# A change to a kernel

A Trainium2 kernel in raw Bass. Each change is traced through the code before it is run; then its result is given, and at the end why.

## The inputs

The reference program's inputs, by name, type and shape:

~~~text
x: float32 [6250, 256]
src: int32 [100000]
dst: int32 [100000]
L0_gnn_W_self: float32 [256, 256]
L0_gnn_W_neigh: float32 [256, 256]
L0_gnn_b: float32 [256]
L0_ffn_gamma: float32 [256]
L0_ffn_beta: float32 [256]
L0_ffn_Wr: float32 [256, 8]
L0_ffn_br: float32 [8]
L0_ffn_W1: float32 [8, 256, 512]
L0_ffn_b1: float32 [8, 512]
L0_ffn_W2: float32 [8, 512, 256]
L0_ffn_b2: float32 [8, 256]
~~~

## The kernel

This version passes the check below. Parts that the changes do not touch are left out, as marked.

~~~python
from contextlib import ExitStack
import concourse.bass as bass
from concourse import mybir
P = 128
F32 = mybir.dt.float32
I32 = mybir.dt.int32
ALU = mybir.AluOpType
ACT = mybir.ActivationFunctionType
AX = mybir.AxisListType
EPS = 1e-5
GT = 4
# ... lines 12 to 17 stand in the diff
    NB = NP // P
    NT = src.shape[1]
    NG = NT // GT
    NI = NG // GS
    DK = D // P
    NE, _, H = w1.shape
    HK = H // P
    R = D + 2
    NJ = (2 * NP + NE * (P - 1)) // P
# ... lines 27 to 33 stand in the diff
        def sem(name):
            return ctx.enter_context(nc.semaphore(name))
        bank = [ctx.enter_context(nc.psum_tensor(f"bank{i}", [P, 512], F32)) for i in range(8)]
        res = sb("res", [P, NB, D])
        w2_sb = res[:, :, :].rearrange("p b d -> p (b d)")[:, 0:HK * NE * D].rearrange("p (k e d) -> p k e d", k=HK, e=NE)
# ... lines 39 to 43 left out
        agg = sb("agg", [P, NB + 1, R])
        ring = sb("ring", [P, GS * GT, R])
        pool_a = ring[:, :, :].rearrange("p a r -> p (a r)")
        onehot = sb("onehot", [P, GS, GT, P])
        onehot_flat = onehot[:, :, :, :].rearrange("p a b c -> p (a b c)")
# ... lines 49 to 53 left out
        gb_sb = sb("gb_sb", [P, 2, DK])
        ident = sb("ident", [P, P])
        upper = sb("upper", [P, P])
        ones = sb("ones", [P, P])
        zrow = sb("zrow", [P, 1, R])
# ... lines 59 to 69 stand in the diff
        in_first = sb("in_first", [P, NG])
        base_f = in_first[0:1, :]
        in_second = sb("in_second", [P, NG])
        n_missed = sb("n_missed", [P, 2])
        missed_i = sb("missed_i", [1, 1], I32)
        stats = sb("stats", [P, NB, 6])
        mv = sb("mv", [P, NB, 2])
        rstd = sb("rstd", [P, NB])
        nmr = sb("nmr", [P, NB])
        stage = [sb("stage", [P, D]), onehot_flat[:, 2 * D:3 * D]]
        stage_t = [onehot_flat[:, s * D:(s + 1) * D].rearrange("p (k t) -> p k t", k=DK) for s in range(2)]
        stage_f = sb("stage_f", [P, DK, P])
# ... lines 82 to 89 left out
        both, total = be(missed, 0), be(missed, 1)
        incl = sb("incl", [P, NB, NE])
        stats_flat = stats[:, :, :].rearrange("p b s -> p (b s)")
        v1 = stats_flat[:, 2 * NB:3 * NB]
        v2 = sb("v2", [P, NB])
        i1 = stats_flat[:, 3 * NB:4 * NB]
        p1 = sb("p1", [P, NB])
# ... lines 97 to 118 stand in the diff
        x_in = [sem(f"x_in{c}") for c in range(LC_N)]
        w2_in = sem("w2_in")
        w1_in = sem("w1_in")
        b2_in = sem("b2_in")
        consts = sem("consts")
        zeroed = sem("zeroed")
        agg_zero = sem("agg_zero")
        ring_ones = sem("ring_ones")
        var_ready = sem("var_ready")
        root_ready = sem("root_ready")
# ... lines 129 to 135 stand in the diff
        miss_bc = sem("miss_bc")
        miss_ready = sem("miss_ready")
        idx_ready = sem("idx_ready")
        gathered = [sem(f"gathered{q}") for q in range(GS)]
        hot_ready = sem("hot_ready")
        summed = [sem(f"summed{q}") for q in range(GS)]
        added = [sem(f"added{q}") for q in range(GS)]
        f_staged = sem("f_staged")
        f_turned = sem("f_turned")
        f_copied = sem("f_copied")
        f_product = sem("f_product")
# ... lines 147 to 150 left out
        m_sum = sem("m_sum")
# ... lines 152 to 154 left out
        n_turned = [sem(f"n_turned{s}") for s in range(2)]
        n_copied = [sem(f"n_copied{s}") for s in range(2)]
        n_product = [sem(f"n_product{s}") for s in range(2)]
        x1_ready = [sem(f"x1_ready{s}") for s in range(2)]
        st1_ready = sem("st1_ready")
        z_ready = sem("z_ready")
        st2_ready = sem("st2_ready")
        xn_ready = sem("xn_ready")
# ... lines 163 to 176 stand in the diff
        xt_ready = sem("xt_ready")
        h_done = sem("h_done")
        h_biased = sem("h_biased")
# ... lines 180 to 183 left out
        y_ready = sem("y_ready")
        y_free = sem("y_free")
        y_biased = sem("y_biased")
        y_added = sem("y_added")
        chain = sem("chain")
        gate = sem("gate")
        gate_pe = sem("gate_pe")
        gate_act = sem("gate_act")
        block = ctx.enter_context(nc.Block())
# ... lines 193 to 199 stand in the diff
            for c in range(LC_N):
                s = slice(c * LC, (c + 1) * LC)
                sp.dma_start(res[:, s, :], x_v[:, s, :]).then_inc(x_in[c], 16)
            sp.dma_start(src_sb[:, :], src).then_inc(src_in, 16)
            sp.dma_start(ws_sb[:, :, :], w_self.rearrange("(k p) n -> p k n", p=P)).then_inc(small_in, 16)
            sp.dma_start(wn_sb[:, :, :], w_neigh.rearrange("(k p) n -> p k n", p=P)).then_inc(small_in, 16)
            sp.dma_start(bg_sb[:, :], b_gnn).then_inc(small_in, 16)
            sp.dma_start(wr_sb[:, :, :], w_r.rearrange("(k p) n -> p k n", p=P)).then_inc(small_in, 16)
            sp.dma_start(br_sb[:, :], b_r.broadcast_to([P, NE])).then_inc(small_in, 16)
            sp.dma_start(gb_sb[:, 0, :], gamma).then_inc(small_in, 16)
            sp.dma_start(gb_sb[:, 1, :], beta).then_inc(small_in, 16)
            for c in range(LC_N):
# ... lines 212 to 222 stand in the diff
                sp.dma_start(w1_sb[:, k, :, :], w1[:, k * P:(k + 1) * P, :].rearrange("e p h -> p e h")).then_inc(w1_in, 16)
            sp.dma_start(b1_sb, b1.broadcast_to([P, NE * H]).rearrange("p (e h) -> p e h", e=NE)).then_inc(w1_in, 16)
            sp.wait_ge(deg_ready, 1)
            sp.dma_start(b2_sb, b2.broadcast_to([P, NE * D]).rearrange("p (e d) -> p e d", e=NE)).then_inc(b2_in, 16)
            sp.dma_start(out[NP:NP + P, :], zrow[:, 0, 0:D]).then_inc(x1_out, 16)
            sp.wait_ge(st1_ready, NB + 1)
            for c in range(LC_N):
                s = slice(c * LC, (c + 1) * LC)
                sp.dma_start(out_v[:, s, :], res[:, s, :]).then_inc(x1_out, 16)
            sp.wait_ge(z_ready, NB)
# ... lines 233 to 268 stand in the diff
                    pool.wait_ge(idx_ready, GS * i + q + 1)
                    pool.wait_ge(summed[q], i + 1)
                    pool.sem_inc(gate, 1)
                    for t in range(GT):
                        pool.indirect_dma_start(ring[:, q * GT + t, 0:D], None, table,
                                                bass.IndirectOffsetOnAxis(idx[:, q, t:t + 1], 0)).then_inc(gathered[q], 16)
            pool.wait_ge(miss_ready, 1)
            n_miss = pool.value_load(missed_i[0:1, 0:1], min_val=0, max_val=NT * P)
            for q in range(GS):
                pool.wait_ge(summed[q], NI + 1)
            with pool.If(n_miss > 0):
                with pool.Fori(0, NT) as t:
                    pool.wait_ge(m_sum, NB * t + 1)
                    pool.tensor_copy(idx[:, 0, 0:1], src_sb[:, bass.ds(t, 1)]).then_inc(m_idx, 1)
                    pool.wait_ge(m_idx, t + 1)
# ... lines 284 to 329 stand in the diff
                act.wait_ge(stats_ready, c + 1)
                for b in range(c * LC, (c + 1) * LC):
                    act.activation(feat[:, b, :], res[:, b, :], ACT.Identity, bias=nmr[:, b:b + 1],
                                   scale=rstd[:, b:b + 1]).then_inc(feat_ready, 1)
            act.wait_ge(feat_ready, NB)
            act.wait_ge(src_in, 16)
            with act.Fori(0, NI) as i:
                for q in range(GS):
                    act.wait_ge(summed[q], i + 1)
                    act.copy(idx[:, q, :], src_sb[:, bass.ds(i * GS * GT + q * GT, GT)]).then_inc(idx_ready, 1)
# ... lines 340 to 349 stand in the diff
                act.wait_ge(n_turned[s], n + 1)
                act.activation(stage[s][:, :], agg[:, bass.ds(b, 1), 0:D], ACT.Copy, scale=rstd[:, bass.ds(b, 1)]).then_inc(n_staged[s], 1)
            def mean_turned(n, s):
                act.wait_ge(n_turned[s], n + 2)
                act.wait_ge(n_product[s], n + 1)
                act.copy(stage_t[s], bank[s][:, 0:D].rearrange("p (k t) -> p k t", k=DK)).then_inc(n_copied[s], 1)
# ... lines 356 to 362 left out
            root(0, NB, LC_N + 1)
            act.wait_ge(st1_ready, NB + 1)
            with act.Fori(0, NB) as b:
                act.activation(agg[:, bass.ds(b, 1), 0:D], res[:, bass.ds(b, 1), :], ACT.Identity,
# ... lines 367 to 378 stand in the diff
            def hidden_turned(j):
                act.wait_ge(gt_done, j + 1)
                if not isinstance(j, int) or j > 0:
                    act.wait_ge(y_done, j)
                act.copy(ht, bank[2][:, :].rearrange("p (k t) -> p k t", k=HK)).then_inc(ht_ready, 1)
            gelu(0)
            hidden_turned(0)
            with act.Fori(1, NJ) as j:
                gelu(j)
# ... lines 388 to 394 stand in the diff
            pe.matmul(bank[6][:, 0:NG], ones[0:1, :], base_f, start=True, stop=True).then_inc(base_bc, 1)
            pe.wait_ge(miss_sum, 1)
            pe.matmul(bank[7][0:1, 0:1], n_missed[:, 0:1], ones[:, 0:1], start=True, stop=True).then_inc(miss_bc, 1)
            pe.wait_ge(small_in, 16 * 7)
            pe.wait_ge(ring_ones, 1)
            def turn(to, block):
                for k in range(DK):
                    last = pe.transpose(to[:, k * P:(k + 1) * P], block[:, k * P:(k + 1) * P], ident[:, :])
                return last
            with pe.Fori(0, NI) as i:
                for q in range(GS):
                    pe.wait_ge(hot_ready, GS * i + q + 1)
                    pe.wait_ge(gathered[q], 16 * GT * (i + 1))
                    pe.wait_ge(added[q], i + 1)
                    for t in range(GT):
                        last = pe.matmul(bank[q][:, 0:D + 1], onehot[:, q, t, :], ring[:, q * GT + t, 0:D + 1],
# ... lines 411 to 424 left out
            with pe.If(n_miss > 0):
                with pe.Fori(0, NT) as t:
                    pe.wait_ge(m_gathered, 16 * (t + 1))
                    pe.sem_inc(gate_pe, 1)
                    with pe.Fori(0, NB) as w:
                        pe.wait_ge(m_hot, NB * t + w + 1)
                        pe.wait_ge(m_add, NB * t + w + 1)
                        pe.matmul(bank[0][:, 0:D + 1], onehot[:, 0, 0, :], ring[:, 0, 0:D + 1],
                                  start=True, stop=True).then_inc(m_sum, 1)
# ... lines 434 to 442 stand in the diff
                                     start=(k == 0), stop=(k == DK - 1))
                last.then_inc(done[s], 1)
            for turns, products in (((n_staged, n_copied, n_turned), (n_copied, x1_ready, wn_sb, D, n_product)),
                                    ((r_staged, r_copied, r_turned), (r_copied, logit_ready, wr_sb, NE, r_product))):
# ... lines 447 to 450 left out
                    turn_block(i + 1, 0, *turns)
                    product(i, 1, *products)
                product(NB // 2, 0, *products)
# ... lines 454 to 460 stand in the diff
            def expert_of(j):
                return pe.value_load(expert_i[0:1, bass.ds(j, 1)], min_val=0, max_val=NE - 1)
            def turn_rows(j, n, s):
                pe.wait_ge(row_in[s], 16 * (n + 1))
# ... lines 465 to 472 stand in the diff
                for k in range(DK):
                    last = pe.matmul(bank[1][:, :], xt[s][:, k, :], w1_sb[:, k, bass.ds(e, 1), :], start=(k == 0), stop=(k == DK - 1))
                last.then_inc(h_done, 1)
            def turn_hidden(j):
                pe.wait_ge(gelu_done, j + 1)
                if not isinstance(j, int) or j > 0:
                    pe.wait_ge(ht_ready, j)
# ... lines 480 to 502 stand in the diff
                for s in range(XS):
# ... lines 504 to 514 stand in the diff
                dve.sem_inc(s, 1)
            links = [0]
            def link(ins):
                links[0] += 1
                ins.then_inc(chain, 1)
                dve.wait_ge(chain, links[0])
# ... lines 521 to 528 left out
            for c in range(LC_N):
                dve.wait_ge(x_in[c], 16)
                for b in range(c * LC, (c + 1) * LC):
                    last = dve.bn_stats(stats[:, b, :], res[:, b, :])
                link(last)
                for b in range(c * LC, (c + 1) * LC):
                    last = dve.bn_aggr(mv[:, b, :], stats[:, b, :])
                link(last)
                scale_and_shift(c * LC, (c + 1) * LC, c + 1).then_inc(stats_ready, 1)
            dve.wait_ge(base_bc, 1)
            dve.wait_ge(consts, 7)
            link(dve.tensor_copy(base_i[:, :], bank[6][:, 0:NG]))
            by_group = inside[:, :].rearrange("p (g t) -> p g t", t=GT)
# ... lines 542 to 559 stand in the diff
            link(dve.tensor_scalar(in_first[:, :], in_second[:, :], -1.0, 1.0, ALU.mult, ALU.add))
            dve.wait_ge(miss_bc, 1)
            dve.tensor_copy(missed_i[:, :], bank[7][0:1, 0:1]).then_inc(miss_ready, 1)
            dve.wait_ge(agg_zero, 1)
# ... lines 564 to 570 stand in the diff
                blk = dve.value_load(block_i[0:1, bass.ds(g, 1)], min_val=0, max_val=NB - 1)
                dve.wait_ge(summed[q], i + 2)
                if q:
                    dve.wait_ge(added[q - 1], i + 2)
                else:
                    dve.wait_ge(added[GS - 1], i + 1)
                for n, mask in ((0, in_first), (1, in_second)):
                    a = agg[:, bass.ds(blk + n, 1), 0:D + 1].rearrange("p o d -> p (o d)")
# ... lines 579 to 589 stand in the diff
                dve.tensor_tensor(r, r, bank[5][:, 0:D], ALU.add).then_inc(res_added, 1)
            n_miss = dve.value_load(missed_i[0:1, 0:1], min_val=0, max_val=NT * P)
            dve.wait_ge(added[GS - 1], NI + 1)
            with dve.If(n_miss > 0):
                with dve.Fori(0, NT) as t:
                    with dve.Fori(0, NB) as w:
                        dve.wait_ge(m_sum, NB * t + w + 1)
# ... lines 597 to 619 left out
            for b in range(NB):
                last = dve.bn_aggr(mv[:, b, :], stats[:, b, :])
            link(last)
            scale_and_shift(0, NB, LC_N + 1).then_inc(st1_ready, 1)
            with dve.Fori(0, NB) as b:
                dve.wait_ge(z_ready, b + 1)
                dve.bn_stats(stats[:, bass.ds(b, 1), :].rearrange("p o d -> p (o d)"),
                             agg[:, bass.ds(b, 1), 0:D].rearrange("p o d -> p (o d)")).then_inc(st2_ready, 1)
            dve.wait_ge(st2_ready, NB)
            for b in range(NB):
# ... lines 630 to 652 stand in the diff
            def over_e(t):
                return t.unsqueeze(2).broadcast_to([P, NB, NE])
            iota_e = iota[:, 0:NE].unsqueeze(1).broadcast_to([P, NB, NE])
# ... lines 656 to 666 left out
            link(dve.tensor_tensor(both, choice1, choice2, ALU.add))
            dve.tensor_tensor(v2[:, :], v2[:, :], v1, ALU.subtract).then_inc(chosen, 1)
            dve.wait_ge(chosen, 2)
            dve.tensor_scalar(v1, p2[:, :], 1.0, None, ALU.add).then_inc(chosen, 1)
# ... lines 671 to 676 stand in the diff
            for e in range(NE):
                last = dve.tensor_tensor_scan(incl[:, :, e], ones_b, total[:, :, e], 0.0, ALU.mult, ALU.add)
            link(last)
            link(dve.tensor_scalar(tiles_i[:, :], incl[:, NB - 1, :], float(P - 1), None, ALU.add))
# ... lines 681 to 685 left out
            link(dve.tensor_tensor(work, work, bank[6][:, 0:BE].rearrange("p (b e) -> p b e", e=NE), ALU.add))
            link(dve.scalar_tensor_tensor(out=work, in0=offset[:, :].unsqueeze(1).broadcast_to([P, NB, NE]), scalar=float(P),
                                          in1=work, op0=ALU.mult, op1=ALU.add))
            for k, choice in ((0, choice1), (1, choice2)):
# ... lines 690 to 704 stand in the diff
                return dve.value_load(expert_i[0:1, bass.ds(j, 1)], min_val=0, max_val=NE - 1)
            def rows_turned(j, s):
                dve.wait_ge(t_done, j + 1)
                for k in range(DK):
                    last = dve.tensor_scalar(xt[s][:, k, :], bank[0][:, k * P:(k + 1) * P], gb_sb[:, 0, k:k + 1],
                                             gb_sb[:, 1, k:k + 1], ALU.mult, ALU.add)
# ... lines 711 to 741 stand in the diff
                dve_step(j, j % XS)
            with dve.Fori(2, NJ // XS - 1) as i:
                for s in range(XS):
# ... lines 745 to 753 stand in the diff
    import concourse.bacc as bacc
    from concourse.bass_utils import run_bass_kernel_spmd
    n, d = x.shape
    lc = LC * P
# ... lines 758 to 782 left out
~~~

## The check

Each version is built for the chip and then run in the instruction-level simulator with its race detector on. The run must end, and the outputs must be finite and agree with the reference within bounds. A version can fail by a data race, a semaphore race, a deadlock, NaN or inf, wrong values, a read of memory that it has not written, or a refusal by the build. The simulator fills memory that was never written with NaN and refuses most reads of bytes that still belong to an earlier tile.

## Change 1, to the kernel above

~~~diff
--- before.py
+++ after.py
@@ -12,6 +12,7 @@
 GS = 4
 LC = 7
 XS = 3
+LM = 7
 LOWEST = -3.0e38
 def build(nc, x, src, dst, w_self, w_neigh, b_gnn, gamma, beta, w_r, b_r, w1, b1, w2, b2, out):
     NP, D = x.shape
@@ -27,7 +28,7 @@
     LC_N = NB // LC
     assert NB % LC == 0 and NG % GS == 0 and NI == NB and NJ % XS == 0 and NB * NE <= 512
     table = nc.dram_tensor("feature_table", [NP, D], F32, kind="Internal").ap()
-    slots = nc.dram_tensor("slot_rows", [NJ * P, R], F32, kind="Internal").ap()
+    rows_tab = nc.dram_tensor("expert_rows", [NP + P, R], F32, kind="Internal").ap()
     with ExitStack() as ctx:
         def sb(name, shape, dt=F32):
             return ctx.enter_context(nc.sbuf_tensor(name, shape, dt))
@@ -59,11 +60,13 @@
         iota = sb("iota", [P, P])
         iota_p = sb("iota_p", [P, 1])
         node_no = sb("node_no", [P, NB])
+        empty_no = sb("empty_no", [P, 1])
         src_sb = sb("src_sb", [P, NT], I32)
         idx = sb("idx", [P, GS, GT], I32)
         dst_i = sb("dst_i", [P, NT], I32)
         inside = sb("inside", [P, NT])
-        target = sb("target", [P, NT])
+        target_all = sb("target", [P, NT + GT])
+        target = target_all[:, 0:NT]
         missed = sb("missed", [P, NT])
         base_i = sb("base_i", [P, NG], I32)
         block_i = sb("block_i", [1, NG], I32)
@@ -97,22 +100,34 @@
         p2 = sb("p2", [P, NB])
         slot_f = stats_flat[:, 0:2 * NB].rearrange("p (k b) -> p k b", k=2)
         slot_i = sb("slot_i", [P, 2, NB], I32)
+        part_i = sb("part_i", [P, 2, NB], I32)
+        slot_row = stats_flat[:, 4 * NB:6 * NB]
+        slot_tile = in_second[:, 0:2 * NB]
+        signed_no = in_second[:, 2 * NB:4 * NB]
         tiles_i = sb("tiles_i", [P, NE], I32)
         tiles_f = sb("tiles_f", [P, NE])
         tiles_c = sb("tiles_c", [P, NE])
         offset = sb("offset", [P, NE])
         reach = onehot_flat[0:1, 0:NJ * NE].rearrange("p (j e) -> p j e", e=NE)
-        iota_j = sb("iota_j", [1, NJ])
         expert_f = in_first[0:1, 0:NJ]
+        hots = onehot_flat[:, 0:2 * LM * P].rearrange("p (s m c) -> p s m c", s=2, m=LM)
+        picks = pool_a[:, NE * D:NE * D + 2 * LM * NJ].rearrange("p (s m j) -> p s m j", s=2, m=LM)
+        of_slot = target[:, 0:NJ]
+        is_empty = target[:, NJ:2 * NJ]
+        of_choice = inside[:, 0:2 * NJ].rearrange("p (j k) -> p j k", k=2)
+        node_i = base_i[:, 0:NJ]
         b2_sb = pool_a[:, 0:NE * D].rearrange("p (e d) -> p e d", e=NE)
-        row = [agg[:, s, :] for s in range(XS)]
-        y_out = [agg[:, XS + s, 0:D] for s in range(XS)]
-        xt = [agg[:, 2 * XS + s, 0:D].rearrange("p (k t) -> p k t", k=DK) for s in range(XS)]
-        row_tail = [sb(f"row_tail{s}", [P, R - D]) for s in range(XS)]
+        behind = res[:, :, :].rearrange("p b d -> p (b d)")[:, HK * NE * D:]
+        row = [behind[:, s * R:(s + 1) * R] for s in range(XS)]
+        y_out = [behind[:, XS * R + s * D:XS * R + (s + 1) * D] for s in range(XS)]
+        xt = [behind[:, XS * (R + D) + s * D:XS * (R + D) + (s + 1) * D].rearrange("p (k t) -> p k t", k=DK) for s in range(XS)]
+        weight = [sb(f"weight{s}", [P, 2]) for s in range(XS)]
         row_id = [sb(f"row_id{s}", [P, 1], I32) for s in range(XS)]
+        add_id = [sb(f"add_id{s}", [P, 1], I32) for s in range(XS)]
         hid = pool_a[:, NE * D:NE * D + H]
         ht = pool_a[:, NE * D + H:NE * D + 2 * H].rearrange("p (k t) -> p k t", k=HK)
-        assert NE * D + 2 * H <= GS * GT * R and 3 * XS <= NB
+        assert NE * D + max(2 * H, 2 * LM * NJ) <= GS * GT * R and HK * NE * D + XS * (R + 2 * D) <= NB * D
+        assert 2 * NJ <= NT and (2 * NB) % (2 * LM) == 0 and NJ <= P
         small_in = sem("small_in")
         dst_in = sem("dst_in")
         src_in = sem("src_in")
@@ -129,7 +144,6 @@
         stats_ready = sem("stats_ready")
         feat_ready = sem("feat_ready")
         table_out = sem("table_out")
-        slots_zero = sem("slots_zero")
         base_ready = sem("base_ready")
         base_bc = sem("base_bc")
         miss_sum = sem("miss_sum")
@@ -163,14 +177,20 @@
         r_staged = [sem(f"r_staged{s}") for s in range(2)]
         r_turned = [sem(f"r_turned{s}") for s in range(2)]
         r_copied = [sem(f"r_copied{s}") for s in range(2)]
+        r_copied_act = [sem(f"r_copied_act{s}") for s in range(2)]
         r_product = [sem(f"r_product{s}") for s in range(2)]
         logit_ready = [sem(f"logit_ready{s}") for s in range(2)]
         x1_out = sem("x1_out")
         chosen = sem("chosen")
         counted = sem("counted")
-        plan_ready = sem("plan_ready")
-        scattered = sem("scattered")
-        p2_set = sem("p2_set")
+        rows_done = sem("rows_done")
+        rows_out = sem("rows_out")
+        picks_ready = [sem(f"picks_ready{s}") for s in range(2)]
+        picked = [sem(f"picked{s}") for s in range(2)]
+        lists_summed = sem("lists_summed")
+        lists_ready = sem("lists_ready")
+        id_set = sem("id_set")
+        weight_set = sem("weight_set")
         row_in = [sem(f"row_in{s}") for s in range(XS)]
         row_free = sem("row_free")
         t_done = sem("t_done")
@@ -193,7 +213,7 @@
         def rows(t):
             return t.rearrange("(b p) d -> p b d", p=P)
         x_v, table_v, out_v = rows(x), rows(table), rows(out[0:NP, :])
-        slots_v = slots.rearrange("(j p) r -> j p r", p=P)
+        rows_v = rows(rows_tab[0:NP, :])
         @block.sync
         def _(sp):
             sp.dma_start(dst_i[:, :], dst).then_inc(dst_in, 16)
@@ -212,11 +232,8 @@
                 s = slice(c * LC, (c + 1) * LC)
                 sp.wait_ge(feat_ready, (c + 1) * LC)
                 sp.dma_start(table_v[:, s, :], feat[:, s, :]).then_inc(table_out, 16)
-            sp.wait_ge(zeroed, 3)
-            NZ = NJ // 7
-            for c in range(7):
-                sp.dma_start(slots.rearrange("(c j p) r -> c p j r", p=P, c=7)[c],
-                             zrow[:, :, :].broadcast_to([P, NZ, R])).then_inc(slots_zero, 16)
+            sp.wait_ge(zeroed, 1)
+            sp.dma_start(rows_tab[NP:NP + P, :], zrow[:, 0, :]).then_inc(rows_out, 16)
             sp.wait_ge(f_staged, NB)
             sp.wait_ge(table_out, 16 * LC_N)
             for k in range(DK):
@@ -233,36 +250,26 @@
             sp.wait_ge(x1_out, 16 * (LC_N + 1))
             for k in range(HK):
                 sp.dma_start(w2_sb[:, k, :, :], w2[:, k * P:(k + 1) * P, :].rearrange("e p d -> p e d")).then_inc(w2_in, 16)
-            sp.wait_ge(scattered, 2 * 16 * NB)
-            def load_row(j, s):
-                sp.dma_start(row[s], slots_v[bass.ds(j, 1), :, :].rearrange("o p r -> (o p) r")).then_inc(row_in[s], 16)
-            for s in range(XS):
-                load_row(s, s)
-            with sp.Fori(1, NJ // XS) as i:
-                for s in range(XS):
-                    sp.wait_ge(row_free, XS * i + s - XS + 1)
-                    load_row(XS * i + s, s)
-            for s in range(XS):
-                sp.wait_ge(row_in[s], 16 * (NJ // XS))
-            sp.wait_ge(y_added, 16 * NJ)
+            sp.wait_ge(rows_done, 1)
+            for c in range(LC_N):
+                s = slice(c * LC, (c + 1) * LC)
+                sp.dma_start(rows_v[:, s, :], agg[:, s, :]).then_inc(rows_out, 16)
+            sp.wait_ge(rows_out, 16 * (LC_N + 1))
         @block.gpsimd
         def _(pool):
             pool.memset(ones[:, :], 1.0).then_inc(consts, 1)
             pool.iota(iota[:, :], [[1, P]], base=0, channel_multiplier=0, allow_small_or_imprecise_dtypes=True).then_inc(consts, 1)
             pool.iota(iota_p[:, :], [[0, 1]], base=0, channel_multiplier=1, allow_small_or_imprecise_dtypes=True).then_inc(consts, 1)
-            pool.iota(node_no[:, :], [[P, NB]], base=0, channel_multiplier=1, allow_small_or_imprecise_dtypes=True).then_inc(consts, 1)
-            pool.iota(iota_j[:, :], [[1, NJ]], base=0, channel_multiplier=0, allow_small_or_imprecise_dtypes=True).then_inc(consts, 1)
+            pool.iota(node_no[:, :], [[P, NB]], base=1, channel_multiplier=1, allow_small_or_imprecise_dtypes=True).then_inc(consts, 1)
+            pool.iota(empty_no[:, :], [[0, 1]], base=NP + 1, channel_multiplier=1, allow_small_or_imprecise_dtypes=True).then_inc(consts, 1)
             pool.wait_ge(consts, 1)
             pool.affine_select(out=ident[:, :], in_=ones[:, :], compare_op=ALU.is_equal, fill=0.0,
                                base=0, pattern=[[-1, P]], channel_multiplier=1).then_inc(consts, 1)
             pool.affine_select(out=upper[:, :], in_=ones[:, :], compare_op=ALU.is_gt, fill=0.0,
                                base=0, pattern=[[1, P]], channel_multiplier=-1).then_inc(consts, 1)
-            pool.memset(zrow[:, :, 0:D + 1], 0.0).then_inc(zeroed, 1)
-            pool.iota(zrow[:, 0, D + 1:R], [[0, 1]], base=NP, channel_multiplier=1, allow_small_or_imprecise_dtypes=True).then_inc(zeroed, 1)
+            pool.memset(zrow[:, :, :], 0.0).then_inc(zeroed, 1)
             pool.memset(ring[:, :, D:D + 1], 1.0).then_inc(ring_ones, 1)
             pool.memset(agg[:, :, :], 0.0).then_inc(agg_zero, 1)
-            pool.wait_ge(agg_zero, 1)
-            pool.sem_inc(zeroed, 1)
             pool.wait_ge(table_out, 16 * LC_N)
             with pool.Fori(0, NI) as i:
                 for q in range(GS):
@@ -284,46 +291,52 @@
                     pool.sem_inc(gate, 1)
                     pool.indirect_dma_start(ring[:, 0, 0:D], None, table,
                                             bass.IndirectOffsetOnAxis(idx[:, 0, 0:1], 0)).then_inc(m_gathered, 16)
-            def staged(b, n, s):
-                pool.wait_ge(xn_ready, b + 1)
-                pool.wait_ge(r_turned[s], n + 1)
+            def copy_id(to, j, n):
+                pool.tensor_copy(to[:, :], node_i[:, bass.ds(j, 1)]).then_inc(id_set, 1)
+                pool.wait_ge(id_set, n)
                 pool.sem_inc(gate, 1)
-                pool.tensor_copy(stage[s][:, :], agg[:, bass.ds(b, 1), 0:D].rearrange("p o d -> p (o d)")).then_inc(r_staged[s], 1)
-            staged(0, 0, 0)
-            with pool.Fori(0, NB // 2) as i:
-                staged(2 * i + 1, i, 1)
-                staged(2 * i + 2, i + 1, 0)
-            pool.wait_ge(plan_ready, 1)
-            pool.wait_ge(slots_zero, 16 * 7)
-            for k in range(2):
-                if k == 1:
-                    pool.wait_ge(p2_set, 1)
-                for b in range(NB):
-                    pool.indirect_dma_start(slots, bass.IndirectOffsetOnAxis(slot_i[:, k, b:b + 1], 0),
-                                            agg[:, b, :], None).then_inc(scattered, 16)
-            pool.wait_ge(x1_out, 16 * (LC_N + 1))
-            def add_rows(j, s):
+            def gather_rows(j, s, n):
+                copy_id(row_id[s], j, n)
+                pool.indirect_dma_start(row[s], None, rows_tab, bass.IndirectOffsetOnAxis(row_id[s][:, :], 0)).then_inc(row_in[s], 16)
+            def add_rows(j, s, n):
+                copy_id(add_id[s], j, n)
                 pool.wait_ge(y_ready, j + 1)
                 pool.sem_inc(gate, 1)
-                pool.indirect_dma_start(out, bass.IndirectOffsetOnAxis(row_id[s][:, :], 0),
+                pool.indirect_dma_start(out, bass.IndirectOffsetOnAxis(add_id[s][:, :], 0),
                                         y_out[s], None, compute_op=ALU.add).then_inc(y_added, 16)
             def added_before(j):
                 pool.wait_ge(y_added, 16 * j)
                 pool.sem_inc(y_free, 1)
-            add_rows(0, 0)
-            for j in range(1, XS):
+            def pool_step(j, s, first=False):
+                if not first:
+                    added_before(j)
+                add_rows(j, s, 2 * j + XS + 2)
+                pool.wait_ge(row_free, j + 2)
+                gather_rows(j + XS + 1, (s + 1) % XS, 2 * j + XS + 3)
+            pool.wait_ge(lists_ready, 1)
+            pool.wait_ge(rows_out, 16 * (LC_N + 1))
+            pool.wait_ge(x1_out, 16 * (LC_N + 1))
+            for j in range(XS):
+                gather_rows(j, j, j + 1)
+            pool.wait_ge(row_free, 1)
+            gather_rows(XS, 0, XS + 1)
+            for j in range(XS):
+                pool_step(j, j, first=(j == 0))
+            with pool.Fori(1, NJ // XS - 2) as i:
+                for s in range(XS):
+                    pool_step(XS * i + s, s)
+            for j in range(NJ - 2 * XS, NJ - XS - 1):
+                pool_step(j, j % XS)
+            for j in range(NJ - XS - 1, NJ):
                 added_before(j)
-                add_rows(j, j)
-            with pool.Fori(1, NJ // XS) as i:
-                for s in range(XS):
-                    added_before(XS * i + s)
-                    add_rows(XS * i + s, s)
+                add_rows(j, j % XS, NJ + 1 + j)
+            pool.wait_ge(y_added, 16 * NJ)
         @block.scalar
         def _(act):
             def root(lo, hi, n):
                 act.wait_ge(var_ready, n)
                 act.activation(rstd[:, lo:hi], rstd[:, lo:hi], ACT.Sqrt).then_inc(root_ready, 1)
-            for s in (f_copied, *n_copied):
+            for s in (f_copied, *n_copied, *r_copied_act):
                 act.sem_inc(s, 1)
             for c in range(LC_N):
                 root(c * LC, (c + 1) * LC, c + 1)
@@ -340,10 +353,9 @@
                     if q == 0:
                         act.wait_ge(f_turned, i + 1)
                         act.copy(stage[0][:, :], feat[:, bass.ds(i, 1), :]).then_inc(f_staged, 1)
-                    if q == 1:
-                        act.wait_ge(f_turned, i + 2)
-                        act.wait_ge(f_product, i + 1)
-                        act.copy(stage_f[:, :, :], bank[4][:, 0:D].rearrange("p (k t) -> p k t", k=DK)).then_inc(f_copied, 1)
+                act.wait_ge(f_turned, i + 2)
+                act.wait_ge(f_product, i + 1)
+                act.copy(stage_f[:, :, :], bank[4][:, 0:D].rearrange("p (k t) -> p k t", k=DK)).then_inc(f_copied, 1)
             act.wait_ge(deg_ready, 1)
             act.wait_ge(f_product, NB + 1)
             def mean(b, n, s):
@@ -367,12 +379,25 @@
                                bias=nmr[:, bass.ds(b, 1)], scale=rstd[:, bass.ds(b, 1)]).then_inc(z_ready, 1)
             root(0, NB, LC_N + 2)
             act.wait_ge(st2_ready, NB + 1)
-            with act.Fori(0, NB) as b:
+            def normal_row(b, n, s):
                 z = agg[:, bass.ds(b, 1), 0:D]
+                act.wait_ge(r_staged[s], n + 1)
+                act.sem_inc(gate_act, 1)
                 act.activation(z, z, ACT.Identity, bias=nmr[:, bass.ds(b, 1)], scale=rstd[:, bass.ds(b, 1)]).then_inc(xn_ready, 1)
+            def turned_half(n, s):
+                act.wait_ge(r_turned[s], n + 2)
+                act.wait_ge(r_product[s], n + 1)
+                act.activation(stage_t[s][:, 0, :], bank[s][:, 0:P], ACT.Identity,
+                               bias=gb_sb[:, 1, 0:1], scale=gb_sb[:, 0, 0:1]).then_inc(r_copied_act[s], 1)
+            normal_row(0, 0, 0)
+            with act.Fori(0, NB // 2) as i:
+                normal_row(2 * i + 1, i, 1)
+                turned_half(i, 0)
+                normal_row(2 * i + 2, i + 1, 0)
+                turned_half(i, 1)
+            turned_half(NB // 2, 0)
             act.wait_ge(chosen, 1)
             act.activation(p2[:, :], v2[:, :], ACT.Exp).then_inc(chosen, 1)
-            act.wait_ge(plan_ready, 1)
             def gelu(j):
                 act.wait_ge(h_biased, j + 1)
                 act.activation(hid, hid, ACT.Gelu).then_inc(gelu_done, 1)
@@ -388,7 +413,7 @@
                 hidden_turned(j)
         @block.tensor
         def _(pe):
-            for s in (*summed, f_turned, f_product, m_sum, *n_turned, *n_product, *r_turned, *r_product):
+            for s in (*picked, *summed, f_turned, f_product, m_sum, *n_turned, *n_product, *r_turned, *r_product):
                 pe.sem_inc(s, 1)
             pe.wait_ge(consts, 7)
             pe.wait_ge(base_ready, 1)
@@ -434,9 +459,13 @@
             def turn_block(n, s, staged, copied, turned):
                 pe.wait_ge(staged[s], n + 1)
                 pe.wait_ge(copied[s], n + 1)
+                if copied is r_copied:
+                    pe.wait_ge(r_copied_act[s], n + 1)
                 turn(bank[s], stage[s]).then_inc(turned[s], 1)
             def product(n, s, copied, used, weights, width, done):
                 pe.wait_ge(copied[s], n + 2)
+                if copied is r_copied:
+                    pe.wait_ge(r_copied_act[s], n + 2)
                 pe.wait_ge(used[s], n + 1)
                 for k in range(DK):
                     last = pe.matmul(bank[2 + s][:, 0:width], stage_t[s][:, k, :], weights[:, k, :],
@@ -454,7 +483,17 @@
             pe.wait_ge(chosen, 3)
             pe.matmul(bank[6][:, 0:BE], upper[:, :], missed[:, 0:BE], start=True, stop=True).then_inc(counted, 1)
             pe.matmul(bank[7][:, 0:BE], ones[:, :], missed[:, 0:BE], start=True, stop=True).then_inc(counted, 1)
-            pe.wait_ge(plan_ready, 1)
+            def zeros_product(**flags):
+                return pe.matmul(bank[4][:, 0:NJ], zrow[:, 0, 0:P], iota[:, 0:NJ], **flags)
+            pe.wait_ge(zeroed, 1)
+            zeros_product(start=True, stop=False)
+            with pe.Fori(0, NB // LM) as i:
+                for s in range(2):
+                    pe.wait_ge(picks_ready[s], i + 1)
+                    for m in range(LM):
+                        last = pe.matmul(bank[4][:, 0:NJ], hots[:, s, m, :], picks[:, s, m, :], start=False, stop=False)
+                    last.then_inc(picked[s], 1)
+            zeros_product(start=False, stop=True).then_inc(lists_summed, 1)
             pe.wait_ge(w1_in, 16 * (DK + 1))
             pe.wait_ge(w2_in, 16 * HK)
             pe.wait_ge(b2_in, 16)
@@ -465,8 +504,7 @@
                 if not isinstance(j, int) or j > 0:
                     pe.wait_ge(xt_ready, j)
                 turn(bank[0], row[s]).then_inc(t_done, 1)
-            def hidden(j, s):
-                e = expert_of(j)
+            def hidden(j, s, e):
                 pe.wait_ge(xt_ready, j + 1)
                 if not isinstance(j, int) or j > 0:
                     pe.wait_ge(h_biased, j)
@@ -480,23 +518,22 @@
                 for k in range(HK):
                     last = pe.transpose(bank[2][:, k * P:(k + 1) * P], hid[:, k * P:(k + 1) * P], ident[:, :])
                 last.then_inc(gt_done, 1)
-            def results(j):
-                e = expert_of(j)
+            def results(j, e):
                 pe.wait_ge(ht_ready, j + 1)
                 if not isinstance(j, int) or j > 0:
                     pe.wait_ge(y_biased, j)
                 for k in range(HK):
                     last = pe.matmul(bank[3][:, 0:D], ht[:, k, :], w2_sb[:, k, bass.ds(e, 1), :], start=(k == 0), stop=(k == HK - 1))
                 last.then_inc(y_done, 1)
-            def pe_step(j, n, s, peeled=False):
+            def pe_step(j, n, s):
+                e, e_before = expert_of(j), expert_of(j - 1)
                 turn_hidden(j - 1)
-                s1 = (s + 1) % XS
-                turn_rows(j + 1, n + (s + 1) // XS, s1)
-                hidden(j, s)
-                results(j - 1)
+                turn_rows(j + 1, n + (s + 1) // XS, (s + 1) % XS)
+                hidden(j, s, e)
+                results(j - 1, e_before)
             turn_rows(0, 0, 0)
             turn_rows(1, 0, 1)
-            hidden(0, 0)
+            hidden(0, 0, expert_of(0))
             for j in (1, 2):
                 pe_step(j, 0, j)
             with pe.Fori(1, NJ // XS - 1) as i:
@@ -504,11 +541,12 @@
                     pe_step(XS * i + s, i, s)
             for j in range(NJ - XS, NJ - 1):
                 pe_step(j, j // XS, j % XS)
+            e, e_before = expert_of(NJ - 1), expert_of(NJ - 2)
             turn_hidden(NJ - 2)
-            hidden(NJ - 1, (NJ - 1) % XS)
-            results(NJ - 2)
+            hidden(NJ - 1, (NJ - 1) % XS, e)
+            results(NJ - 2, e_before)
             turn_hidden(NJ - 1)
-            results(NJ - 1)
+            results(NJ - 1, e)
         @block.vector
         def _(dve):
             for s in (*added, res_added, m_add, *x1_ready, *logit_ready, *r_copied):
@@ -542,18 +580,18 @@
             link(dve.tensor_tensor(by_group, dst_i[:, :].rearrange("p (g t) -> p g t", t=GT),
                                    base_i[:, :].unsqueeze(2).broadcast_to([P, NG, GT]), ALU.subtract))
             link(dve.tensor_scalar(missed[:, :], inside[:, :], 0.0, None, ALU.is_ge))
-            link(dve.tensor_scalar(target[:, :], inside[:, :], float(P), None, ALU.is_lt))
-            link(dve.tensor_tensor(inside[:, :], missed[:, :], target[:, :], ALU.mult))
-            link(dve.tensor_scalar(target[:, :], inside[:, :], -1.0, 1.0, ALU.mult, ALU.add))
-            link(dve.tensor_reduce(n_missed[:, 0:1], target[:, :], AX.X, ALU.add))
+            link(dve.tensor_scalar(target, inside[:, :], float(P), None, ALU.is_lt))
+            link(dve.tensor_tensor(inside[:, :], missed[:, :], target, ALU.mult))
+            link(dve.tensor_scalar(target, inside[:, :], -1.0, 1.0, ALU.mult, ALU.add))
+            link(dve.tensor_reduce(n_missed[:, 0:1], target, AX.X, ALU.add))
             dve.sem_inc(miss_sum, 1)
-            link(dve.scalar_tensor_tensor(out=missed[:, :], in0=dst_i[:, :], scalar=1.0, in1=target[:, :],
+            link(dve.scalar_tensor_tensor(out=missed[:, :], in0=dst_i[:, :], scalar=1.0, in1=target,
                                           op0=ALU.add, op1=ALU.mult))
             link(dve.tensor_scalar(missed[:, :], missed[:, :], -1.0, None, ALU.add))
             link(dve.tensor_scalar(dst_i[:, :], dst_i[:, :], P - 1, None, ALU.bitwise_and))
-            link(dve.scalar_tensor_tensor(out=target[:, :], in0=dst_i[:, :], scalar=1.0, in1=inside[:, :],
+            link(dve.scalar_tensor_tensor(out=target, in0=dst_i[:, :], scalar=1.0, in1=inside[:, :],
                                           op0=ALU.add, op1=ALU.mult))
-            link(dve.tensor_scalar(target[:, :], target[:, :], -1.0, None, ALU.add))
+            link(dve.tensor_scalar(target, target, -1.0, None, ALU.add))
             link(dve.tensor_scalar(block_i[:, :], base_i[0:1, :], 7, None, ALU.arith_shift_right))
             link(dve.tensor_scalar(base_i[:, :], base_i[:, :], P - 1, None, ALU.bitwise_and))
             link(dve.tensor_scalar(in_second[:, :], base_i[:, :], iota_p[:, 0:1], None, ALU.is_gt))
@@ -564,7 +602,7 @@
             def one_hots(i, q):
                 dve.wait_ge(summed[q], i + 1)
                 dve.tensor_tensor(onehot[:, q, :, :], iota[:, :].unsqueeze(1).broadcast_to([P, GT, P]),
-                                  target[:, bass.ds(i * GS * GT + q * GT, GT)].unsqueeze(2).broadcast_to([P, GT, P]),
+                                  target_all[:, bass.ds(i * GS * GT + q * GT, GT)].unsqueeze(2).broadcast_to([P, GT, P]),
                                   ALU.is_equal).then_inc(hot_ready, 1)
             def add_sums(i, q):
                 g = i * GS + q
@@ -579,11 +617,13 @@
                     last = dve.scalar_tensor_tensor(out=a, in0=bank[q][:, 0:D + 1], scalar=mask[:, bass.ds(g, 1)],
                                                     in1=a, op0=ALU.mult, op1=ALU.add)
                 last.then_inc(added[q], 1)
+            dve.memset(target_all[:, NT:NT + GT], -1.0).then_inc(chain, 1)
+            links[0] += 1
+            dve.wait_ge(chain, links[0])
+            one_hots(0, 0)
             with dve.Fori(0, NI) as i:
-                one_hots(i, 0)
                 for q in range(GS):
-                    if q + 1 < GS:
-                        one_hots(i, q + 1)
+                    one_hots(i + (q + 1) // GS, (q + 1) % GS)
                     add_sums(i, q)
                 dve.wait_ge(f_product, i + 2)
                 r = res[:, bass.ds(i, 1), :].rearrange("p o d -> p (o d)")
@@ -630,23 +670,29 @@
                 last = dve.bn_aggr(mv[:, b, :], stats[:, b, :])
             link(last)
             scale_and_shift(0, NB, LC_N + 2).then_inc(st2_ready, 1)
+            def normal_block(b, n, s):
+                dve.wait_ge(r_turned[s], n + 1)
+                dve.tensor_scalar(stage[s][:, :], agg[:, bass.ds(b, 1), 0:D], rstd[:, bass.ds(b, 1)], nmr[:, bass.ds(b, 1)],
+                                  ALU.mult, ALU.add).then_inc(r_staged[s], 1)
             def turned(n, s):
                 dve.wait_ge(r_turned[s], n + 2)
                 dve.wait_ge(r_product[s], n + 1)
-                for k in range(DK):
-                    last = dve.tensor_scalar(stage_t[s][:, k, :], bank[s][:, k * P:(k + 1) * P], gb_sb[:, 0, k:k + 1],
-                                             gb_sb[:, 1, k:k + 1], ALU.mult, ALU.add)
-                last.then_inc(r_copied[s], 1)
+                dve.tensor_scalar(stage_t[s][:, 1, :], bank[s][:, P:2 * P], gb_sb[:, 0, 1:2],
+                                  gb_sb[:, 1, 1:2], ALU.mult, ALU.add).then_inc(r_copied[s], 1)
             def logit_block(b, n, s):
                 dve.wait_ge(r_product[s], n + 2)
                 dve.tensor_tensor(inside[:, bass.ds(b * NE, NE)], bank[2 + s][:, 0:NE], br_sb[:, :],
                                   ALU.add).then_inc(logit_ready[s], 1)
-            turned(0, 0)
+            dve.wait_ge(st2_ready, NB + 1)
+            normal_block(0, 0, 0)
             with dve.Fori(0, NB // 2) as i:
+                normal_block(2 * i + 1, i, 1)
+                turned(i, 0)
+                logit_block(2 * i, i, 0)
+                normal_block(2 * i + 2, i + 1, 0)
                 turned(i, 1)
-                logit_block(2 * i, i, 0)
-                turned(i + 1, 0)
                 logit_block(2 * i + 1, i, 1)
+            turned(NB // 2, 0)
             logit_block(NB - 1, NB // 2, 0)
             dve.wait_ge(logit_ready[0], NB // 2 + 2)
             dve.wait_ge(logit_ready[1], NB // 2 + 1)
@@ -671,6 +717,9 @@
             dve.wait_ge(chosen, 3)
             link(dve.reciprocal(p1[:, :], v1))
             link(dve.tensor_tensor(p2[:, :], p2[:, :], p1[:, :], ALU.mult))
+            dve.wait_ge(xn_ready, NB)
+            dve.tensor_copy(agg[:, 0:NB, D], p1[:, :])
+            dve.tensor_copy(agg[:, 0:NB, D + 1], p2[:, :]).then_inc(rows_done, 1)
             dve.wait_ge(counted, 2)
             link(dve.tensor_copy(total, bank[7][:, 0:BE].rearrange("p (b e) -> p b e", e=NE)))
             ones_b = ones[:, 0:NB]
@@ -690,15 +739,36 @@
                 link(dve.tensor_tensor(total, choice, work, ALU.mult))
                 link(dve.tensor_reduce(slot_f[:, k, :], total, AX.X, ALU.add))
             link(dve.tensor_copy(slot_i[:, :, :], slot_f))
-            link(dve.tensor_tensor(reach, iota_j[:, :].unsqueeze(2).broadcast_to([1, NJ, NE]),
+            link(dve.tensor_tensor(reach, iota[0:1, 0:NJ].unsqueeze(2).broadcast_to([1, NJ, NE]),
                                    tiles_c[0:1, :].unsqueeze(1).broadcast_to([1, NJ, NE]), ALU.is_ge))
             link(dve.tensor_reduce(expert_f, reach, AX.X, ALU.add))
             link(dve.tensor_scalar(expert_i[:, :], expert_f, float(NE - 1), None, ALU.min))
-            dve.wait_ge(xn_ready, NB)
-            link(dve.tensor_copy(agg[:, 0:NB, D + 1], node_no[:, :]))
-            dve.tensor_copy(agg[:, 0:NB, D], p1[:, :]).then_inc(plan_ready, 1)
-            dve.wait_ge(scattered, 16 * NB)
-            dve.tensor_copy(agg[:, 0:NB, D], p2[:, :]).then_inc(p2_set, 1)
+            link(dve.tensor_scalar(part_i[:, :, :], slot_i[:, :, :], P - 1, None, ALU.bitwise_and))
+            link(dve.tensor_copy(slot_row, part_i[:, :, :].rearrange("p k b -> p (k b)")))
+            link(dve.tensor_scalar(slot_i[:, :, :], slot_i[:, :, :], 7, None, ALU.arith_shift_right))
+            link(dve.tensor_copy(slot_tile, slot_i[:, :, :].rearrange("p k b -> p (k b)")))
+            dve.tensor_copy(signed_no[:, 0:NB], node_no[:, :])
+            link(dve.tensor_scalar(signed_no[:, NB:2 * NB], node_no[:, :], -1.0, None, ALU.mult))
+            def pick(i, s):
+                m0 = 2 * LM * i + LM * s
+                dve.wait_ge(picked[s], i + 1)
+                dve.tensor_tensor(hots[:, s, :, :], iota[:, :].unsqueeze(1).broadcast_to([P, LM, P]),
+                                  slot_row[:, bass.ds(m0, LM)].unsqueeze(2).broadcast_to([P, LM, P]), ALU.is_equal)
+                for m in range(LM):
+                    last = dve.tensor_scalar(picks[:, s, m, :], iota[:, 0:NJ], slot_tile[:, bass.ds(m0 + m, 1)],
+                                             signed_no[:, bass.ds(m0 + m, 1)], ALU.is_equal, ALU.mult)
+                last.then_inc(picks_ready[s], 1)
+            with dve.Fori(0, NB // LM) as i:
+                for s in range(2):
+                    pick(i, s)
+            dve.wait_ge(lists_summed, 1)
+            link(dve.tensor_scalar(of_choice[:, :, 1], bank[4][:, 0:NJ], 0.0, None, ALU.is_lt))
+            link(dve.tensor_scalar(of_choice[:, :, 0], of_choice[:, :, 1], -1.0, 1.0, ALU.mult, ALU.add))
+            link(dve.tensor_copy(is_empty, bank[4][:, 0:NJ]))
+            link(dve.scalar_tensor_tensor(out=of_slot, in0=is_empty, scalar=-1.0, in1=is_empty, op0=ALU.mult, op1=ALU.max))
+            link(dve.tensor_scalar(is_empty, of_slot, 0.0, None, ALU.is_equal))
+            link(dve.scalar_tensor_tensor(out=of_slot, in0=is_empty, scalar=empty_no[:, 0:1], in1=of_slot, op0=ALU.mult, op1=ALU.add))
+            dve.tensor_scalar(node_i, of_slot, -1.0, None, ALU.add).then_inc(lists_ready, 1)
             dve.wait_ge(w1_in, 16 * (DK + 1))
             dve.wait_ge(b2_in, 16)
             def expert_of(j):
@@ -711,31 +781,33 @@
                 last.then_inc(xt_ready, 1)
                 if not isinstance(j, int) or j >= XS:
                     dve.wait_ge(y_ready, j - XS + 1)
-                dve.tensor_copy(row_tail[s][:, :], row[s][:, D:R]).then_inc(row_free, 1)
-            def hidden_bias(j):
-                e = expert_of(j)
+                dve.tensor_tensor(weight[s][:, :], row[s][:, D:R],
+                                  of_choice[:, bass.ds(j, 1), :].rearrange("p o k -> p (o k)"), ALU.mult).then_inc(row_free, 1)
+            def hidden_bias(j, e):
                 dve.wait_ge(h_done, j + 1)
                 if not isinstance(j, int) or j > 0:
                     dve.wait_ge(gt_done, j)
                 dve.tensor_tensor(hid, bank[1][:, :], b1_sb[:, bass.ds(e, 1), :].rearrange("p o h -> p (o h)"),
                                   ALU.add).then_inc(h_biased, 1)
-            def weighted(j, s):
-                e = expert_of(j)
+            def weighted(j, s, e):
+                dve.wait_ge(row_free, j + 1)
+                dve.tensor_tensor(weight[s][:, 0:1], weight[s][:, 0:1], weight[s][:, 1:2], ALU.add).then_inc(weight_set, 1)
                 dve.wait_ge(y_done, j + 1)
                 if not isinstance(j, int) or j >= XS:
                     dve.wait_ge(y_free, j - XS + 1)
-                dve.tensor_copy(row_id[s][:, :], row_tail[s][:, 1:2])
                 dve.tensor_tensor(y_out[s], bank[3][:, 0:D], b2_sb[:, bass.ds(e, 1), :].rearrange("p o d -> p (o d)"),
                                   ALU.add).then_inc(y_biased, 1)
                 dve.wait_ge(y_biased, j + 1)
-                dve.tensor_scalar(y_out[s], y_out[s], row_tail[s][:, 0:1], None, ALU.mult).then_inc(y_ready, 1)
+                dve.wait_ge(weight_set, j + 1)
+                dve.tensor_scalar(y_out[s], y_out[s], weight[s][:, 0:1], None, ALU.mult).then_inc(y_ready, 1)
             def dve_step(j, s):
+                e, e_before = expert_of(j), expert_of(j - 1)
                 rows_turned(j + 1, (s + 1) % XS)
-                hidden_bias(j)
-                weighted(j - 1, (s - 1) % XS)
+                hidden_bias(j, e)
+                weighted(j - 1, (s - 1) % XS, e_before)
             rows_turned(0, 0)
             rows_turned(1, 1)
-            hidden_bias(0)
+            hidden_bias(0, expert_of(0))
             for j in range(1, XS + 1):
                 dve_step(j, j % XS)
             for j in range(XS + 1, 2 * XS):
@@ -745,9 +817,10 @@
                     dve_step(XS * i + s, s)
             for j in range(NJ - XS, NJ - 1):
                 dve_step(j, j % XS)
-            hidden_bias(NJ - 1)
-            weighted(NJ - 2, (NJ - 2) % XS)
-            weighted(NJ - 1, (NJ - 1) % XS)
+            e, e_before = expert_of(NJ - 1), expert_of(NJ - 2)
+            hidden_bias(NJ - 1, e)
+            weighted(NJ - 2, (NJ - 2) % XS, e_before)
+            weighted(NJ - 1, (NJ - 1) % XS, e)
 def kernel(x, src, dst, L0_gnn_W_self, L0_gnn_W_neigh, L0_gnn_b, L0_ffn_gamma, L0_ffn_beta, L0_ffn_Wr, L0_ffn_br,
            L0_ffn_W1, L0_ffn_b1, L0_ffn_W2, L0_ffn_b2):
     import numpy as np
~~~

### Trace

1. Hunks in order.
   - Constants: `LM`, and the table `rows_tab` replaces `slots`.
   - Buffers: `empty_no`, `target_all`, `part_i`, `weight`, `add_id`, with `hots`, `picks`, `of_slot`, `is_empty`, `of_choice`, `node_i` aliased. `row`, `y_out`, `xt` move to `res`.
   - Semaphores: `r_copied_act`, `rows_done`, `rows_out`, `picks_ready`, `picked`, `lists_summed`, `lists_ready`, `id_set`, `weight_set`.
   - SP: a zero row, then the row table; no row loads. Pool: gathers rows by list instead of scattering slots, and no longer stages.
   - ACT: the `f_copied` copy moves to the end of the trip; `normal_row` and `turned_half` are new.
   - PE: list matmuls in bank 4, extra waits, expert registers passed in. DVE: one-hots one group ahead, `normal_block`, half of `turned`, `pick`, lists, weights.

2. Sizes. Old `NZ = NJ // 7`, `NB % LC`, `NJ % XS` and the loops ending at `NB - 1` with `NB // 2` fit NB=49, NE=8, NJ=105, NG=196, NT=784; D=256, R=258, H=512 fit DK=2 and HK=4. The asserts hold: 2048 + max(1024, 1470) = 3518 of 4128; 8192 + 3·770 = 10502 of 12544; 210 of 784; 98 % 14 = 0; 105 of 128. `hots` takes 1792 of 2048 and `in_second` holds 98 + 98 = 196 exactly. `slot_row` is stats 196:294 of 294, clear of `slot_f`, `v1` and `i1`. SBUF growth is about 424 bytes against the 420 of `iota_j`.

3. One-hots ahead. `one_hots(0, 0)` passes on the pre-increment of `summed[0]`. In trip i, q=3 asks for (i+1, 0) and waits `summed[0]` ≥ i+2, which PE's sum (i, 0) gives. The last call reads `target_all` 784:788, written by the memset. `hot_ready` ends one above the last PE wait, harmlessly. That extra write to `onehot[:, 0]` precedes later DVE work, and ACT's later use of `stage_t` is behind `deg_ready`.

4. Could the moved `f_copied` copy starve PE? In trip i ACT's index copies wait `summed[q]` ≥ i+1, met by the previous trip. All four indices are out before ACT waits `f_turned` ≥ i+2, so they never depend on the current product. PE's feature lines are left out, but no printed ACT wait before the last index copy needs a sum of the same trip.

5. Constants. `consts` still counts seven: ones, iota, iota_p, node_no, empty_no, ident, upper. `zeroed` reaches 1 with one memset of all of `zrow`; SP and PE wait for 1. `agg_zero` keeps its DVE wait.

6. Normalisation. `normal_block(0,0,0)` needs `r_turned[0]` ≥ 1, pre-incremented, and comes after `st2_ready` ≥ NB+1, so nmr is written. ACT overwrites z in place only after `r_staged[s]` ≥ n+1, closing the write-after-read. At i=23 the blocks are 47 and 48, and `turned(24, 0)` and `turned_half(24, 0)` end it. PE's product needs both `r_copied[s]` and `r_copied_act[s]` ≥ n+2; both start at 1. The DVE operands are `[P,256]` out and `[P,1,256]` in. The passing ACT line `act.activation(stage[s][:, :], agg[:, bass.ds(b, 1), 0:D]` has that mismatch, but on another builder; the element counts agree and the unit dimension adds no step. A small residual risk.

7. Do the two halves collide? DVE reads `bank[s][:, P:2 * P]` and ACT reads `bank[s][:, 0:P]`, both behind only `r_turned[s]` ≥ n+2 and `r_product[s]` ≥ n+1. Nothing orders them, and they share a bank and all quadrants. The Trainium skill's PSUM page says two engines reading one bank and quadrant at once raise a collision on the chip, even at disjoint columns. Here the check is the simulator with its race detector. Both accesses are reads of finished bytes; no write is unordered against them, since PE's next turn into `bank[s]` waits for both copies. As memory ordering the result is fixed; as bank conflict it is real on silicon. Whether the detector counts read against read is not stated, so this stays the main risk.

8. Row table. DVE waits `xn_ready` ≥ NB, then writes columns D and D+1 and raises `rows_done` on the second. A later vector instruction's completion covers the earlier one on a strict FIFO engine. SP sends seven blocks; `rows_out` totals 16·8 = 128, the exact waited value.

9. Lists. `pick` runs 7 trips of 2 × 7 columns: 98. `picked` begins at 1; `pick(0, s)` passes and `pick(1, s)` waits for 2, after PE's reads. `hots` overlays `reach` and `stage_t`, all finished through the logit waits and links. `picks` overlays `hid` and `ht`, written only after `lists_summed`. Bank 4's previous reader, ACT's `f_copied` copy, is complete before the list matmuls, since PE has waited for `f_copied`. The first zero product with `start=True` sets all 105 columns; later matmuls accumulate; DVE reads after the closing product. Node b·128+p carries ±(node+1), at most 6272, exact in fp32. Zero becomes NP+1+p, minus one giving NP+p, inside both tables.

10. `signed_no[:, 0:NB]` has no increment of its own; the next instruction is linked, so its completion follows. `slot_tile`, `slot_row` and `of_choice` are linked before use. `node_i` is Pool's only, behind `lists_ready`. PE's `expert_of(0)` lost `plan_ready`, but `picks_ready` follows the linked write of `expert_i`.

11. Pool counts. Gathers 0..2 make `id_set` 1..3; gather 3 makes 4. Step 0: add waits 5, gather 4 waits 6. Step 50: 105 and 106. Loop j=3..98, then 99 and 100 gather 103 and 104, ending at 206. The j=101 add waits 105+1+101 = 207, and j=104 waits 210. Counts match.

12. Pool reuse. Gather j+4 overwrites row slot (j+1)%3, freed by `row_free` ≥ j+2, raised after DVE's tail read, which follows `t_done`. `row_id[s]` is safe by the same chain through `row_in`. `add_id[s]` follows `y_added` ≥ 16j. Deadlock? Add j needs `y_ready` ≥ j+1 from DVE step j+1, which needs row j+2, gathered at step j-2. `weighted(j)` needs `y_free` ≥ j-2, raised at the start of Pool step j-2. No cycle.

13. Aliasing in `res`: Pool waits for all `x1_out` increments before the first gather, and w2 fills only elements 0..8191. `y_out` and `xt` are written after a row arrives.

14. Weights: first choice keeps p1, second p2, the sum gated by `weight_set` ≥ j+1. `rows_turned(j+3)` waits `y_ready` ≥ j+1 before rewriting. Empty slots carry zero weights and finite rows. A node's two slots lie in tiles of different experts, so no index repeats inside one add.

15. Weighing. No missing write, count error, cycle or wrong value follows from the printed lines. The riskiest new access is the simultaneous read of one bank in step 7. PE's waits on both `r_copied` and `r_copied_act` close its data ordering, though not the chip-level collision. If anything stops this version, a bank conflict reported there is the likeliest. The forecast is that it passes.

Verdict before the run: it passes the check (chance of passing: 66 in 100).

### Result

The version failed with a data race.

~~~text
PsumBankConflict: PSUM bank conflict (core 0): DVE READ(bank0) and the earlier Activation READ(bank0) both use PSUM bank 0, partitions 0-31, and nothing orders them: the earlier instruction is Activation instruction #502 and engine DVE is only synchronized with Activation instructions through #499.
Prior Instruction I-776 : ACT Activation wait:S[r_product0]>=R[Activation_tmp_751] out=[dt.float32@onehot_set:[[2048, 128], [1, 128]]] in=[dt.float32@bank0_set:[[512, 128], [1, 128]], dt.float32@gb_sb_set+2:[[4, 128], [1, 1]], dt.float32@gb_sb_set:[[4, 128], [1, 1]], 0] func=ActivationFunctionType.Identity  update:S[r_copied_act0]++1
Current Instruction I-2441 : DVE TensorScalarPtr wait:S[r_product0]>=R[DVE_tmp_2417] out=[dt.float32@onehot_set+128:[[2048, 128], [1, 128]]] in=[dt.float32@bank0_set+128:[[512, 128], [1, 128]], dt.float32@gb_sb_set+1:[[4, 128], [1, 1]], dt.float32@gb_sb_set+3:[[4, 128], [1, 1]]] op0=AluOpType.mult reverse0=False op1=AluOpType.add reverse1=False apply_transpose=False is_tensor_scalar_addr=False is_scalar_tensor_tensor=False is_tensor_tensor_scan=False negate_second_output=False  update:S[r_copied0]++1
~~~

## Trying a fix

Step 7 found it: Activation I-776 in `turned_half` and DVE I-2441 in `turned` read `bank0`, partitions 0-31, unordered. A repair can order the reads; `r_copied_act[s]` already counts ACT's read, so DVE waits for it. No other printed pair does this.

~~~diff
--- before.py
+++ after.py
@@ -678,4 +678,5 @@
                 dve.wait_ge(r_turned[s], n + 2)
                 dve.wait_ge(r_product[s], n + 1)
+                dve.wait_ge(r_copied_act[s], n + 2)
                 dve.tensor_scalar(stage_t[s][:, 1, :], bank[s][:, P:2 * P], gb_sb[:, 0, 1:2],
                                   gb_sb[:, 1, 1:2], ALU.mult, ALU.add).then_inc(r_copied[s], 1)
~~~

`r_copied_act[s]` starts at 1, so `turned_half(n, s)` makes it n + 2 and DVE reads only then. ACT's next read of that bank follows PE's turn, which waits for DVE's `r_copied[s]`. ACT needs only blocks that DVE staged before this wait, so no cycle forms. The risk left is a fault in the list or expert phases that this one hid; the counts recheck there, so a pass is likely. Chance of passing: 80 in 100.

The patched version passed the check.

The pass confirms that ordering the two reads was enough, with no second fault in that run; a chip was not run. It is a cure: DVE reads only after ACT's completed read. The overlap of the two reads is given up. A wait in `turned_half` for `r_copied[s]` to reach n + 2 would order the reads the other way; that was not run. "ACT needs only blocks that DVE staged" is too narrow: `r_product[s]` also needs earlier copies and logit sums, which DVE issues before this wait. The order of PE's turns and products stands partly in the left-out lines 447 to 450, so that no cycle forms rests on the pass and not on the printed code alone.

## Why change 1 failed

The Trainium skill's PSUM page gives the rule: two engines may not use one bank and 32-partition quadrant at once, reads against reads included, and disjoint columns do not help. Before the change DVE alone read both halves, `for k in range(DK)` in `turned`, so one queue held them. A chip could meet the fault too where the reads overlap: colliding readers there mostly get wrong data.

The trace in hindsight. Step 7 found the exact pair and then let it go. It left as a doubt whether the detector counts read against read; the page that it cites rules such reads out on the chip, and the run showed that the detector reports them. Two waits on the same PE semaphores, with no ACT-to-DVE order between the reads, were enough to decide it.

Step 15's "No missing write, count error, cycle or wrong value follows" sits badly with step 7, since a colliding read can return wrong data on silicon. PE's waits on both copies order PE's later work and leave the two reads free against each other.

The list, gather and `id_set` counts of steps 9 and 11 recount correctly.

To carry over. When a change splits PSUM accesses between engines, check bank and 32-partition quadrant rather than columns: accesses of two engines to one bank and quadrant, reads included, need an order between them, or must go to separate banks or quadrants.
